# A change to a kernel

A Trainium2 kernel in raw Bass. Each change is traced through the code before it is run; then its result is given, and at the end why.

## The inputs

From the reference program:

~~~python
kernel_name = 'mk_adaln_attn_ffn_d1_seqx_r8_0cfcb1'
~~~

The reference program's inputs, by name, type and shape:

~~~text
x: float32 [8, 128, 128]
cond_1024: float32 [8, 128]
L0_cond_Wx: float32 [128, 128]
L0_cond_Wh: float32 [128, 128]
L0_cond_b: float32 [128]
L0_attn_latent_w: float32 [128, 36]
L0_attn_latent_b: float32 [36]
L0_attn_Wd_w: float32 [16, 128, 36]
L0_attn_Wd_b: float32 [16, 36]
L0_attn_out_w: float32 [576, 128]
L0_attn_out_b: float32 [128]
L0_cond2_conv_b: float32 [128]
L0_cond2_Wp: float32 [128, 128]
L0_cond2_bp: float32 [128]
L0_cond2_Ws: float32 [128, 64]
L0_cond2_bs: float32 [64]
L0_cond2_A_log: float32 [64]
L0_cond2_dt_log: float32 [64]
L0_cond2_Wo: float32 [64, 128]
L0_cond2_bo: float32 [128]
L0_ffn_Wqkv: float32 [6, 128, 3072]
L0_ffn_q_scale: float32 [6, 64]
L0_ffn_k_scale: float32 [6, 64]
L0_ffn_Wo: float32 [6, 1024, 128]
L0_ffn_ln_g: float32 [6, 128]
L0_ffn_ln_b: float32 [6, 128]
L0_ffn_W1: float32 [6, 128, 682]
L0_ffn_b1: float32 [6, 682]
L0_ffn_W2: float32 [6, 341, 128]
L0_ffn_b2: float32 [6, 128]
~~~

## The kernel

This version passes the check below. Parts that the changes do not touch are left out, as marked.

~~~python
from contextlib import ExitStack
import concourse.bass as bass
import numpy as np
from concourse import mybir
ALU = mybir.AluOpType
ACT = mybir.ActivationFunctionType
AX_X = mybir.AxisListType.X
F32 = mybir.dt.float32
BF16 = mybir.dt.bfloat16
F32R = mybir.dt.float32r
I32 = mybir.dt.int32
P = 128
NB = 8
T = 128
D = 128
MASKED = -1e30
AH, AL = 16, 36
ODD = 64
SN = 64
HT_AT = 3
DEPTH, FH, FD, WIN = 6, 16, 64, 32
INNER = FH * FD
# ... lines 23 to 27 left out
BANK = 512
TANH_CLAMP = 7.99881172180175781
SMALL_SQ = float(np.float32(0.0004) * np.float32(0.0004))
TANH_N = (-2.76076847742355e-16, 2.00018790482477e-13, -8.60467152213735e-11, 5.12229709037114e-08,
          1.48572235717979e-05, 6.37261928875436e-04, 4.89352455891786e-03)
TANH_Q = (1.19825839466702e-06, 1.18534705686654e-04, 2.26843463243900e-03, 4.89352518554385e-03)
# ... lines 34 to 42 stand in the diff
RING = 4
def constants():
    half = np.arange(0, FD, 2, dtype=np.float32)
# ... lines 46 to 50 left out
    scale = (base[None, :] ** power[:, None]).astype(np.float32)
    cos, sin = np.cos(freqs), np.sin(freqs)
    rot = [np.concatenate(a, 1) for a in (
        (SCORE_SCALE * cos * scale, SCORE_SCALE * cos * scale), (SCORE_SCALE * sin * scale, -SCORE_SCALE * sin * scale),
        (cos / scale, cos / scale), (sin / scale, -sin / scale))]
# ... lines 56 to 72 left out
def program(nc, A, out):
    ctx = ExitStack()
    with ctx:
        def sb(name, shape, dt=F32):
            return ctx.enter_context(nc.sbuf_tensor(name, shape, dt))
        def sem(name):
            return ctx.enter_context(nc.semaphore(name))
        bank = ctx.enter_context(nc.psum_tensor("bank", [P, 8, BANK], F32))
        eye = sb("eye", [P, P])
# ... lines 82 to 89 left out
        wh = sb("wh", [D, D])
        rnn_b = sb("rnn_b", [D, 1])
# ... lines 92 to 108 left out
        qkv_w = sb("qkv_w", [D, 2, 3 * INNER])
# ... lines 110 to 121 left out
        X = sb("X", [P, NB, D])
# ... lines 123 to 125 left out
        prob = sb("prob", [P, FH * T])
# ... lines 127 to 145 left out
        small = sb("small", [SN, 8])
# ... lines 147 to 173 left out
        def own(which, *shape):
            size, at = int(np.prod(shape)), own_at[which]
            own_at[which] = at + size
            flat = bank[:, OWN_BANKS[which], at:at + size]
            if len(shape) == 1:
                return flat
            names = "abc"[:len(shape)]
            return flat.rearrange("p (%s) -> p %s" % (" ".join(names), " ".join(names)),
# ... lines 182 to 188 stand in the diff
        f_guess = own(0, NB, 3, 4)
        c_upper = sb("c_upper", [P, NB, 3, 3])
# ... lines 191 to 202 left out
        h_now = sb("h_now", [P, NB])
# ... lines 204 to 209 left out
        tri = [tile[:] for tile in (qT, kT)]
        guess_x = b1[:].rearrange("p a n -> p (a n)")[:, 0:NB * (D + 1)].rearrange("p (n k) -> p n k", k=D + 1)
# ... lines 212 to 220 stand in the diff
        in_att = sem("in_att")
        in_gate = sem("in_gate")
# ... lines 223 to 234 left out
        w_split = sem("w_split")
        rnn_op = sem("rnn_op")
# ... lines 237 to 243 stand in the diff
        diag_x_ready = [sem("diag_x%d" % half) for half in range(2)]
        zeros_ready = sem("zeros_ready")
# ... lines 246 to 250 left out
        x_scanned = sem("x_scanned")
        less_guess = sem("less_guess_x")
# ... lines 253 to 255 left out
        sum_ready = [sem("sum_h"), sem("sum_x")]
        h_made = sem("h_made")
        h_static = sem("h_static")
        own_const = sem("own_const")
# ... lines 260 to 267 stand in the diff
        a_kvT = sem("a_kvT")
        a_kn = sem("a_kn")
# ... lines 270 to 352 left out
        def value(eng, x):
            return x if isinstance(x, int) else eng.snap(x)
# ... lines 355 to 364 left out
        def _(sp):
# ... lines 366 to 370 left out
            sp.dma_start(wh[:], A["L0_cond_Wh"]).then_inc(in_rnn, 16)
            sp.dma_start(rnn_b[:], column("L0_cond_b")).then_inc(in_rnn, 16)
# ... lines 373 to 399 left out
            for src, dst in (("L0_ffn_ln_g", ln_g), ("L0_ffn_ln_b", ln_b)):
                sp.dma_start(dst[:], A[src].rearrange("l c -> c l"), allow_slow_non_contiguous=True).then_inc(in_gate, 16)
            def load_layer(layer, half):
# ... lines 403 to 412 left out
                ):
                    sp.dma_start(dst, src).then_inc(in_w, 16)
            def send_diagonals_x(step, slot):
                for d in range(2):
                    src = x_part[d][:, step, :] if isinstance(step, int) else x_part[d][:, bass.ds(step, 1), :].rearrange(
                        "p a n -> p (a n)")
                    dst = bass.AP(ring.tensor, (slot * P * 2 + d) * NB * D, [[2 * NB * D + 1, P], [D, NB], [1, 1]])
                    sp.dma_start(dst, src.unsqueeze(2), allow_slow_non_contiguous=True).then_inc(diag_x_sent, 16)
            def bring_diagonals_x(slot, half):
                rows = slice(4 * half, 4 * half + 4)
                sp.dma_start(diag[1][:, :, rows, :].bitcast(F32), ring[slot][:, :, rows, :]).then_inc(diag_x_ready[half], 16)
# ... lines 424 to 428 left out
            sp.wait_ge(x_split, 1)
# ... lines 430 to 441 left out
            sp.wait_ge(rest_ready[1], 1)
            bring_diagonals_x(1, 0)
            with sp.Fori(0, T // RING) as turn:
                for u in range(RING):
                    t = RING * turn + u
                    sp.wait_ge(rest_ready[1], value(sp, 2 * t + 2))
                    bring_diagonals_x((u + 1) % RING, 1)
                    sp.wait_ge(rest_ready[1], value(sp, 2 * t + 3))
                    bring_diagonals_x((u + 2) % RING, 0)
# ... lines 451 to 458 stand in the diff
            for layer in range(2, DEPTH):
                sp.wait_ge(in_w, LAYER_LOADS * layer)
# ... lines 461 to 466 left out
        def _(pool):
            for tile in (f_add[:], rest_seq, fix_add):
                pool.memset(tile, 0.0)
            pool.memset(xT[:, T:T + 2, :], 0.0)
# ... lines 471 to 477 stand in the diff
            for block_, series in enumerate(BLOCKS):
                if block_ != 1:
# ... lines 480 to 486 left out
            pool.memset(guess_x[:, :, 0:1], OFFSET).then_inc(rnn_const, 1)
# ... lines 488 to 504 left out
            for layer in range(DEPTH):
                for n in range(2):
                    pool.tensor_tensor(rope_l[:, layer, 2 * n:2 * n + 2, :], rope[:, 2 * n:2 * n + 2, :],
                                       qk_scale[:, n, layer, :].unsqueeze(1).to_broadcast([P, 2, FD]), ALU.mult)
            pool.wait_ge(cond_ready, 1)
            for k in range(NB):
                pool.tensor_scalar(conv_w[:, k, :], wp[:], condT[:, k:k + 1], None, ALU.mult)
            def triangle(n, src, half, done):
                rows = slice(4 * half, 4 * half + 4)
                pool.tensor_tensor(tri[n][:, rows, :], upto[:].unsqueeze(1).to_broadcast([P, 4, D]),
                                   src[:, rows].unsqueeze(2).to_broadcast([P, 4, D]), ALU.mult).then_inc(done, 1)
            def place_sums_x(half, count):
# ... lines 517 to 534 stand in the diff
            pool.tensor_scalar(minus_eye, eye[:], -1.0, None, ALU.mult).then_inc(rnn_const, 1)
            pool.wait_ge(xT_sb, 2)
            for half in range(2):
# ... lines 538 to 542 left out
            with pool.Fori(0, T) as t:
                this, two = value(pool, t + 1), value(pool, 2 * t)
                counts = [value(pool, two + n) for n in (1, 2, 3, 4)]
                pool.wait_ge(h_static, this)
                triangle(0, h_now[:], 1, tri_h_second)
                pool.wait_ge(split_h, this)
                diagonal(0, 0, 0, part[:, 0, 0:4], diag_upper_h)
# ... lines 550 to 556 stand in the diff
                    triangle(1, later, half, tri_x)
                pool.wait_ge(x_scanned, this)
                place_sums_x(0, counts[2])
                place_sums_x(1, counts[3])
            pool.wait_ge(h_static, T + 1)
            pool.tensor_copy(hT[:, :, T + HT_AT], h_now[:]).then_inc(h_ready, 1)
            pool.wait_ge(in_att, IN_ATT)
            pool.wait_ge(xT_pe, 2)
            pool.tensor_tensor(x_tok[:], x_tok[:], outb[:].unsqueeze(1).to_broadcast([P, NB, D]),
                               ALU.add).then_inc(pool_up, 1)
# ... lines 567 to 571 left out
            def slot(i, par, new, score, mid, old, ahead):
                def link(ins, semaphore, count):
                    ins.then_inc(semaphore, 1)
                    pool.wait_ge(semaphore, count)
                i = value(pool, i)
                def rotated(c):
# ... lines 578 to 582 left out
                    pool.tensor_tensor(o, c_, s_[:, :, ::-1, :], ALU.add).then_inc(rot_sum, 1)
# ... lines 584 to 591 left out
                def scaled(c):
                    pool.wait_ge(rot_sum, four + (c + 1))
                    pool.tensor_tensor(heads_of(qk[:, c, :], 8), heads_of(qk[:, c, :], 8),
                                       rs[:, c, :].unsqueeze(2).to_broadcast([P, 8, FD]),
                                       ALU.mult).then_inc(qk_ready, 1)
# ... lines 597 to 600 left out
                def add_bias():
                    half = place(pool, i - 2)[2]
                    pool.tensor_tensor(xmb[:, par, :], xm[:, par, :], one(b2, half), ALU.add).then_inc(xmb_ready, 1)
# ... lines 604 to 625 left out
        def _(act):
            act.wait_ge(xT_pe, 2)
            act.copy(xT[:, 0:T, 4:8].rearrange("c t b -> c b t"), heads_of(bank[:, 1, :], 4, T)).then_inc(xT_sb, 1)
            act.wait_ge(bp_pe, 1)
            act.activation(bpc[:], bank[:, 3, 0:1], ACT.Identity, bias=bp[:], scale=1.0).then_inc(bpc_ready, 1)
            def lower_h():
                for n in range(4, 8):
                    ins = act.activation(diag[0][:, 1, n, :], eye[:], ACT.Copy, scale=part[:, 1, n:n + 1])
                ins.then_inc(diag_lower_h[1], 1)
            def triangle_mid():
                for n in (2, 3):
                    ins = act.activation(tri[0][:, n, :], upto[:], ACT.Copy, scale=h_now[:, n:n + 1])
                ins.then_inc(tri_h_mid, 1)
            def take_sums_x(half, count):
                sums_ = bank[:, SUM_BANKS_X[half], :]
                act.wait_ge(sum_ready[1], count)
                act.activation(guess_x[:, 4 * half:4 * half + 4, 1:], sums_.rearrange("p (n k) -> p n k", k=D),
# ... lines 643 to 670 stand in the diff
            act.wait_ge(banks_begun, 1)
            for half in range(2):
# ... lines 673 to 675 left out
            with act.Fori(0, T) as t:
                this, two = value(act, t + 1), value(act, 2 * t)
# ... lines 678 to 694 stand in the diff
                place_rests_x(0, counts[2])
                place_rests_x(1, counts[3])
            def latent(i, par, new, mid, old, ahead):
# ... lines 698 to 700 left out
                def exp(n, sub):
                    act.wait_ge(a_sub, sub)
                    act.activation(prob[:, 1024 * n:1024 * n + 1024], prob[:, 1024 * n:1024 * n + 1024], ACT.Exp,
                                   scale=float(D // AH) ** -0.5).then_inc(a_exp, 1)
                def probs(c):
                    act.wait_ge(a_pT, four + (c - 3))
                    act.copy(probT[:, 4 * c:4 * c + 4, :], heads_of(bank[:, 4 + c % 2, :], 4, T)).then_inc(a_pTe, 1)
                if new:
                    act.wait_ge(a_kv, i + 1)
                    act.activation(kvT[:, par, :], bank[0:ODD + AL, 7, 0:T], ACT.Identity, bias=latb[:],
                                   scale=1.0).then_inc(a_kvT, 1)
                if mid:
                    exp(1, two)
                if new:
                    act.wait_ge(a_kn, i + 1)
                    act.copy(kv[:, par, 0:AL], bank[:, 7, T:T + AL]).then_inc(a_kna, 1)
# ... lines 717 to 719 left out
                if old:
                    act.wait_ge(a_x1T, i - 1)
                    act.copy(x1T[:, par, NB - 1:], bank[:, 1, 0:T]).then_inc(a_x1Te, 1)
# ... lines 723 to 726 left out
                    act.activation(one(gate_c, b), bank[SN:2 * SN, 0, 0:T], ACT.Tanh, bias=bpc[SN:2 * SN, :],
                                   scale=1.0).then_inc(g_pre, 1)
# ... lines 729 to 733 left out
                if mid:
                    for c in (0, 1):
                        act.wait_ge(a_pv, two + (c - 1))
                        act.copy(attT[:, 4 * c:4 * c + 4, :], heads_of(bank[:, 6 + c, :], 4, T)).then_inc(a_zTe, 1)
# ... lines 738 to 743 left out
            act.activation(gate_e[:], gate_e[:], ACT.Exp, scale=-1.0).then_inc(g_a, 1)
            act.wait_ge(g_a, 2)
            act.activation(gate_e[:], gate_e[:], ACT.Ln, bias=1.0).then_inc(g_a, 1)
            def bring(unit, par):
                act.wait_ge(x_ready, unit + 1)
                act.copy(xs[:, par, :], one(X, place(act, unit)[0])).then_inc(xs_ready, 1)
            def shifted(unit, par):
                act.wait_ge(xT_ready, unit + 1)
                act.copy(xsT[0:64, par, :], bank[0:64, 4, 0:T])
                act.copy(xsT[64:128, par, 1:T], bank[64:128, 4, 0:T - 1]).then_inc(xsT_ready, 1)
            def slot(i, par, new, score, mid, old, ahead):
# ... lines 755 to 762 left out
                def values(c):
# ... lines 764 to 766 left out
                    act.copy(v_tok[:, par, 8 * c:8 * c + 8, :], heads_of(bank[:, c, :], 8)).then_inc(v_ready, 1)
                def probs(c):
                    act.wait_ge(pT_ready[c % 2], two + (c // 2 - 3))
                    act.copy(probT[:, 4 * c:4 * c + 4, :], heads_of(bank[:, 4 + c % 2, :], 4, T)).then_inc(
                        pT_copied[c % 2], 1)
                def turned(c):
                    act.wait_ge(qkT_ready[c % 2], two + (c // 2 - 1))
                    dst = (qT, kT)[c % 2]
                    h = 4 * (c // 2)
                    act.copy(dst[:, h:h + 4, :], heads_of(bank[:, 4 + c % 2, :], 4, T)).then_inc(qkT_copied[c % 2], 1)
# ... lines 777 to 790 left out
                def normed():
                    layer = place(act, i - 3)[1]
                    act.wait_ge(xnT_ready, i - 2)
                    act.activation(xnT[:], bank[:, 6, 0:T], ACT.Identity, scale=ln_g[:, bass.ds(layer, 1)],
                                   bias=ln_b[:, bass.ds(layer, 1)]).then_inc(xnT_copied, 1)
# ... lines 796 to 801 left out
                def hidden():
                    act.wait_ge(hgT_ready, i - 2)
                    act.copy(hgT[:, 0:2, :], heads_of(bank[:, 7, 0:2 * T], 2, T))
                    act.copy(hgT[0:FI - 256, 2, :], bank[0:FI - 256, 7, 2 * T:3 * T]).then_inc(hgT_copied, 1)
# ... lines 806 to 852 left out
            act.copy(warm[:], eye[:, 0:2]).then_inc(warm_ready, 1)
# ... lines 854 to 856 left out
        def _(dve):
# ... lines 858 to 875 left out
            count = [0]
            def step(ins):
                count[0] += 1
                ins.then_inc(rnn_op, 1)
                return count[0]
            def after(n):
                dve.wait_ge(rnn_op, n)
            def upper(dst, src):
                return step(dve.tensor_scalar(dst.bitcast(I32), src.bitcast(I32), UPPER, None, ALU.bitwise_and))
            def tt(dst, a, b, op):
# ... lines 886 to 891 stand in the diff
                n_u = upper(part[:, 0, :], h_own)
# ... lines 893 to 910 stand in the diff
            def tanh():
                xc, big, q0_big, xt = (q_tmp[:, n, :] for n in range(4))
                cells = [P, NB, 3, 3]
                n_x = step(dve.tensor_scalar(clamped, pre, TANH_CLAMP, -TANH_CLAMP, ALU.min, ALU.max))
                n_x = step(dve.tensor_scalar(xc, pre, TANH_CLAMP, -TANH_CLAMP, ALU.min, ALU.max))
                after(n_x)
                one_, other = (a.unsqueeze(2).unsqueeze(3).to_broadcast(cells) for a in (clamped, xc))
                n_z = tt(f_keep[:, :, :, 1:4], one_, other, ALU.mult)
                n_w = tt(fix_keep[:, :, :, 1:10:3], one_, other, ALU.mult)
                after(n_z)
                z = f_keep[:, :, 0, 1]
                n_f = step(dve.tensor_tensor_scan(
                    f_guess.rearrange("p n a k -> p (n a k)"), f_keep.rearrange("p n a k -> p (n a k)"),
                    f_add[:].rearrange("p n a k -> p (n a k)"), 0.0, ALU.mult, ALU.add))
# ... lines 925 to 934 left out
                halves = f_part[:].rearrange("p (n a k) c -> p n a k c", a=3, k=3)
                n_h = upper(halves[:, :, :, :, 0], low)
# ... lines 937 to 955 left out
                n_h = upper(quot_part[:, :, 0], nq)
# ... lines 957 to 972 left out
                tt(q_seq[:, :, 0], clamped, fix_trace[:, :, 1, 8], ALU.mult)
                after(tt(q_seq[:, :, 5], nq, fix_trace[:, :, 2, 9], ALU.mult))
                dve.tensor_tensor_scan(
                    q_trace.rearrange("p n k -> p (n k)"), q_keep.rearrange("p n k -> p (n k)"),
                    q_seq[:].rearrange("p n k -> p (n k)"), 0.0, ALU.mult, ALU.add).then_inc(h_made, 1)
# ... lines 978 to 980 left out
            for n, w in enumerate((wh, wx)):
                w_upper = w_tmp[:, n, :]
                after(upper(w_upper, w[:]))
                dve.tensor_copy(w_part[:, n, 0], w_upper)
                dve.tensor_tensor(w_part[:, n, 1], w[:], w_upper, ALU.subtract).then_inc(w_split, 1)
# ... lines 986 to 992 stand in the diff
                dve.sem_clear(rnn_op)
                for u in range(UNROLL):
# ... lines 995 to 1017 stand in the diff
                scores = bank[:, 2:4, :].rearrange("p a (h t) -> p (a h) t", t=T)
                dve.wait_ge(ready, count + 1)
                dve.tensor_reduce(mx[:, n, :], scores, AX_X, ALU.max).then_inc(done_max, 1)
                dve.wait_ge(done_max, count + 1)
                dve.tensor_tensor(prob[:, 1024 * n:1024 * n + 1024].rearrange("p (h t) -> p h t", t=T), scores,
                                  mx[:, n, :].unsqueeze(2).to_broadcast([P, 8, T]), ALU.subtract).then_inc(done_sub, 1)
            def latent(i, par, new, mid, old, ahead):
                i = value(dve, i)
                two = value(dve, 2 * i)
                def normalise_latent(n):
                    rows = prob[:, 1024 * n:1024 * n + 1024].rearrange("p (h t) -> p h t", t=T)
                    count = two + (n - 1)
                    dve.wait_ge(a_exp, count)
                    dve.tensor_reduce(den[:, n, :], rows, AX_X, ALU.add).then_inc(a_den, 1)
                    dve.wait_ge(a_den, count)
                    dve.reciprocal(rden[:, 8 * n:8 * n + 8], den[:, n, :]).then_inc(a_rd, 1)
                    dve.wait_ge(a_rd, count)
                    dve.tensor_tensor(rows, rows, rden[:, 8 * n:8 * n + 8].unsqueeze(2).to_broadcast([P, 8, T]),
                                      ALU.mult).then_inc(a_norm, 1)
                if mid:
                    normalise_latent(0)
                if new:
                    for c in (0, 1):
                        dve.wait_ge(a_q, 2 * i + (c + 1))
                        dve.tensor_tensor(qT[0:ODD + AL, 4 * c:4 * c + 4, :], heads_of(bank[0:ODD + AL, c, :], 4, T),
                                          wdb[:, 4 * c:4 * c + 4].unsqueeze(2).to_broadcast([ODD + AL, 4, T]),
                                          ALU.add).then_inc(a_qT, 1)
# ... lines 1045 to 1049 left out
                if mid:
# ... lines 1051 to 1054 left out
                    dve.tensor_tensor(x1s[:, 1 - par, :], bank[:, 6, 0:D], one(x_tok, j), ALU.add).then_inc(a_x1, 1)
# ... lines 1056 to 1077 left out
            dve.tensor_copy(small[:, 2:3], small[:, 1:2]).then_inc(g_y, 1)
            for c in (0, 1):
                dve.wait_ge(g_out, c + 1)
                dve.tensor_tensor(X[:, 4 * c:4 * c + 4, :], heads_of(bank[:, c, :], 4, D),
                                  bo2[:].unsqueeze(1).to_broadcast([P, 4, D]), ALU.add).then_inc(x_ready, NB // 2)
            def slot(i, par, new, score, mid, old, ahead):
# ... lines 1084 to 1087 left out
                def rotate(c):
# ... lines 1089 to 1092 left out
                    for n, dst in ((0, rot_c), (1, rot_s)):
                        table = rope_l[:, bass.ds(layer, 1), 2 * (c % 2) + n, :]
                        ins = dve.tensor_tensor(heads_of(dst[:, c % 2, :], 8), head, table.to_broadcast([P, 8, FD]),
                                                ALU.mult)
                    ins.then_inc(rot_ready, 1)
                def squares(c):
                    dve.tensor_reduce(ss[:, c, :], heads_of(sq[:, c % 2, :], 8), AX_X, ALU.add).then_inc(ss_ready, 1)
# ... lines 1100 to 1105 left out
                def subtract():
# ... lines 1107 to 1118 left out
                def normalise(n):
                    dve.wait_ge(s_rden[n], i)
                    dve.tensor_tensor(rows_of(n), rows_of(n),
                                      rden[:, 8 * n:8 * n + 8].unsqueeze(2).to_broadcast([P, 8, T]),
                                      ALU.mult).then_inc(p_ready, 1)
                two = value(dve, 2 * i)
                if old:
                    batch_k, _, half_k = place(dve, i - 3)
                    bias = one(b1, half_k)
                    count = value(dve, 2 * i - 5)
                if mid:
                    mine = xm[:, par, :]
                def gate_bias():
                    dve.wait_ge(hg_ready, count)
                    dve.tensor_tensor(gate_in[:], bank[:, 7, 0:FI], bias[:, FI:2 * FI], ALU.add).then_inc(gate_ready, 1)
                def value_bias():
                    dve.wait_ge(hg_ready, count + 1)
                    dve.tensor_tensor(bank[:, 6, 0:FI], bank[:, 6, 0:FI], bias[:, 0:FI], ALU.add).then_inc(val_ready, 1)
                def gated():
                    dve.wait_ge(val_ready, i - 2)
                    dve.wait_ge(gelu_ready, i - 2)
                    dve.tensor_tensor(hg[:], bank[:, 6, 0:FI], gate_g[:], ALU.mult).then_inc(mul_ready, 1)
                def add_attended():
                    dve.wait_ge(o_ready, i - 1)
                    dve.tensor_tensor(mine, bank[:, 6, 0:D], one(X, place(dve, i - 2)[0]), ALU.add).then_inc(xm_ready, 1)
# ... lines 1144 to 1151 left out
                def add_hidden():
                    dve.wait_ge(y_ready, i - 2)
                    dve.wait_ge(xmb_ready, i - 2)
                    dve.tensor_tensor(one(X, batch_k), bank[:, 7, 0:D], xmb[:, 1 - par, :], ALU.add).then_inc(x_ready, 1)
                def norm():
                    dve.wait_ge(rstd_ready, i - 1)
                    dve.tensor_scalar(xn[:, 0:64], mine[:, 0:64], mv[:, 0:1], rstd[:, 1:2], ALU.subtract, ALU.mult)
                    dve.tensor_scalar(xn[:, 64:128], bank[:, 6, 0:64], mv[:, 0:1], rstd[:, 1:2], ALU.subtract,
                                      ALU.mult).then_inc(xn_ready, 1)
# ... lines 1161 to 1198 left out
                if score:
                    normalise(1)
# ... lines 1201 to 1212 stand in the diff
            pe.wait_ge(in_x, 64)
            for half in range(2):
                for b in range(4):
                    ins = pe.transpose(bank[:, half, b * T:(b + 1) * T], x_tok[:, 4 * half + b, :], eye[:])
                ins.then_inc(xT_pe, 1)
            pe.transpose(bank[:, 2, 0:NB], cond[:], eye[0:NB, 0:NB]).then_inc(cond_pe, 1)
            pe.wait_ge(in_const, IN_CONST)
            pe.matmul(bank[:, 3, 0:1], wp[:], conv_b[:], start=True, stop=True).then_inc(bp_pe, 1)
            def times(dst, n, w, d, a, b):
                return pe.matmul(dst, w_part[:, n, w], diag[n][:, d, a:b, :].rearrange("p n k -> p (n k)"),
                                 start=False, stop=True, skip_group_check=True)
            def sums_x(half, count):
                pe.wait_ge(tri_x, count)
# ... lines 1226 to 1236 stand in the diff
                a, b = 4 * half, 4 * half + 4
                at = bank[:, REST_BANKS_X[half], :]
                rows = at.rearrange("p (n k) -> p n k", k=D)
                pe.wait_ge(guessed, count)
                pe.wait_ge(less_guess, count)
                pe.matmul(rows, eye[:], guess_x[:, a:b, 0:D], start=False, stop=True, skip_group_check=True)
# ... lines 1243 to 1246 left out
                ins.then_inc(rest_ready[1], 1)
# ... lines 1248 to 1252 left out
            for bnk in REST_BANKS_X:
                ins = pe.matmul(bank[:, bnk, :], eye[:], x_tok[:, 0:4, :].rearrange("p n k -> p (n k)"), start=True, stop=True)
# ... lines 1255 to 1259 left out
            offset_h()
            with pe.Fori(0, T) as t:
# ... lines 1262 to 1293 stand in the diff
                    ins = pe.transpose(dst[:, m * T:(m + 1) * T], src[:, cols + m * P:cols + (m + 1) * P], eye[:])
                ins.then_inc(done, 1)
            def prob_block(h):
                return 1024 * (h // 8) + 512 * (h % 2) + P * (h % 8 // 2)
            def probs_transposed(c, done):
                for m in range(4):
                    at = prob_block(4 * c + m)
                    ins = pe.transpose(bank[:, 4 + c % 2, m * T:(m + 1) * T], prob[:, at:at + P], eye[:])
                ins.then_inc(done, 1)
            def mask(which):
                for bnk in (2, 3):
                    pe.matmul(bank[:, bnk, :], eye16[:], masks[:, which, :], start=True, stop=True)
            def scores(n, q, k, width, done):
                for m in range(4):
                    for odd in (0, 1):
                        rows = slice(64 * odd, 64 * odd + width)
                        ins = pe.matmul(bank[:, 2 + odd, m * T:(m + 1) * T], q[rows, 4 * n + m, :], k(rows, 4 * n + m),
                                        start=False, stop=True, skip_group_check=True)
                ins.then_inc(done, 1)
            def latent(i, par, new, mid, old, ahead):
# ... lines 1314 to 1330 left out
                if new:
# ... lines 1332 to 1345 left out
                    pe.transpose(bank[:, 7, T:T + ODD + AL], kvT[:, par, :], eye[0:ODD + AL, 0:ODD + AL]).then_inc(
# ... lines 1347 to 1352 left out
                if old:
# ... lines 1354 to 1356 left out
                    pe.transpose(bank[:, 1, 0:T], x1s[:, par, :], eye[:]).then_inc(a_x1T, 1)
# ... lines 1358 to 1387 left out
            pe.wait_ge(pool_up, 3)
            pe.wait_ge(h_ready, T + 1)
# ... lines 1390 to 1396 stand in the diff
            for half in range(2):
                for b in range(4):
# ... lines 1399 to 1401 left out
            def turn(unit, par):
                pe.wait_ge(xs_ready, unit + 1)
                pe.transpose(bank[:, 4, 0:T], xs[:, par, :], eye[:]).then_inc(xT_ready, 1)
            def slot(i, par, new, score, mid, old, ahead):
# ... lines 1406 to 1445 left out
                def all_scores(n):
                    for which in range(2):
                        pe.wait_ge(qkT_copied[which], two + (n - 1))
# ... lines 1449 to 1475 left out
                def turn_normed():
                    pe.wait_ge(xn_ready, i - 2)
                    pe.transpose(bank[:, 6, 0:T], xn[:], eye[:]).then_inc(xnT_ready, 1)
# ... lines 1479 to 1577 left out
~~~

## The check

Each version is built for the chip and then run in the instruction-level simulator with its race detector on. The run must end, and the outputs must be finite and agree with the reference within bounds. A version can fail by a data race, a semaphore race, a deadlock, NaN or inf, wrong values, a read of memory that it has not written, or a refusal by the build. The simulator fills memory that was never written with NaN and refuses most reads of bytes that still belong to an earlier tile.

## Change 1, to the kernel above

~~~diff
--- before.py
+++ after.py
@@ -34,9 +34,10 @@
 BLOCKS = (TANH_N[0:4], TANH_N[3:7], TANH_Q)
 CLEAR = ((0, 0, 0), (0, 2, 5), (0, 3, 8))
 UPPER = -4096
-REST_BANKS_H, REST_BANKS_X = (2, 3), (4, 6)
+REST_BANKS_H, GUESS_BANKS_H, MINUS_BANKS_H = (0, 3), (1, 4), (2, 5)
 SUM_BANKS_X = REST_BANKS_H
-OWN_BANKS = (5, 7)
+REST_BANKS_X = MINUS_BANKS_H
+OWN_BANKS = (6, 7)
 Q_TERMS = 7
 OFFSET = 12.0
 UNROLL = 4
@@ -182,7 +183,7 @@
                                   **dict(zip(names[1:], shape[1:])))
         pre = own(0, NB)
         offset = sb("offset", [P, 2])
-        offset16 = sb("offset16", [1, D + BANK], BF16)
+        offset16 = sb("offset16", [1, 2 * D + BANK], BF16)
         signs = sb("signs", [P, 2])
         f_keep = own(0, NB, 3, 4)
         f_add = sb("f_add", [P, NB, 3, 4])
@@ -212,9 +213,14 @@
         x_part = [tile[:].rearrange("p b c -> p (b c)").rearrange("p (t n) -> p t n", n=NB) for tile in (X, X1)]
         w_tmp = qk[:, 0:2, 0:D]
         minus_eye = qk[:, 2, 0:P]
-        adds = [qkv_w[:, n, :].rearrange("p (n i c) -> p n i c", n=NB, c=3) for n in range(2)]
-        bias_at = [tile[:, :, D - 1, 2] for tile in adds]
-        chain = [qkv_w[:, n, :].rearrange("p (n i) -> p n i", n=NB) for n in range(2)]
+        adds = qkv_w[:, 1, :].rearrange("p (n i c) -> p n i c", n=NB, c=3)
+        bias_at = adds[:, :, D - 1, 2]
+        chain = qkv_w[:, 1, :].rearrange("p (n i) -> p n i", n=NB)
+        guess_h = qkv_w[:, 0, 0:NB * D].rearrange("p (n k) -> p n k", n=NB)
+        def bank_rows(which):
+            return bank[:, which, :].rearrange("p (n k) -> p n k", k=D)
+        minus_h = [bank_rows(which) for which in MINUS_BANKS_H]
+        links_h = [bank[:, first:first + 3, :].rearrange("p c (n k) -> p n k c", k=D) for first in REST_BANKS_H]
         ring = nc.dram_tensor('diag_ring', (RING, P, 2, NB, D), F32, kind='Internal').ap()
         in_x = sem("in_x")
         in_rnn = sem("in_rnn")
@@ -237,7 +243,7 @@
         h_ready = sem("h_ready")
         split_h = sem("split_h")
         x_split = sem("x_split")
-        guess_placed = sem("guess_placed_h")
+        guess_copied = sem("guess_copied_h")
         minus_placed = [sem("minus_placed_h%d" % half) for half in range(2)]
         diag_upper_h = sem("diag_upper_h")
         diag_lower_h = [sem("diag_lower_h%d" % half) for half in range(2)]
@@ -260,8 +266,10 @@
         guessed = sem("guessed_x")
         diff_ready = sem("diff_h")
         rest_ready = [sem("rest_h"), sem("rest_x")]
-        rest_placed = [sem("rest_placed_h"), sem("rest_placed_x")]
-        sum_placed = [sem("sum_placed_h"), sem("sum_placed_x")]
+        rest_placed_x = sem("rest_placed_x")
+        sum_placed_x = sem("sum_placed_x")
+        x_folded = sem("x_folded")
+        h_folded = sem("h_folded")
         a_q = sem("a_q")
         a_qT = sem("a_qT")
         a_kv = sem("a_kv")
@@ -451,8 +459,8 @@
                     sp.wait_ge(diag_x_sent, value(sp, 32 * t + 32 * RING))
                     send_diagonals_x(value(sp, (t + RING) % T), u)
             sp.wait_ge(h_ready, T + 1)
-            sp.wait_ge(rest_placed[1], 2 * T + 2)
-            sp.wait_ge(sum_placed[1], 2 * T + 2)
+            sp.wait_ge(rest_placed_x, 2 * T + 2)
+            sp.wait_ge(sum_placed_x, 2 * T + 2)
             load_layer(0, 0)
             sp.wait_ge(in_w, LAYER_LOADS)
             load_layer(1, 1)
@@ -471,7 +479,8 @@
             pool.memset(offset[:, 0:1], -OFFSET)
             pool.memset(offset[:, 1:2], OFFSET)
             pool.memset(offset16[:, 0:D], 1.0)
-            pool.memset(offset16[:, D:], OFFSET)
+            pool.memset(offset16[:, D:2 * D], -1.0)
+            pool.memset(offset16[:, 2 * D:], OFFSET)
             pool.memset(signs[:, 0:1], 1.0)
             pool.memset(signs[:, 1:2], -1.0).then_inc(rnn_const, 1)
             pool.wait_ge(rnn_const, 1)
@@ -517,18 +526,14 @@
                 rows = slice(4 * half, 4 * half + 4)
                 src = guess_x[:, rows, 1:]
                 pool.wait_ge(guessed, count)
-                pool.tensor_tensor(adds[1][:, rows, :, 1], src,
+                pool.tensor_tensor(adds[:, rows, :, 1], src,
                                    offset[:, 0:1].unsqueeze(2).to_broadcast([P, 4, D]), ALU.add)
-                pool.tensor_scalar(adds[1][:, rows, 0:D - 1, 2], src[:, :, 0:D - 1], -1.0, OFFSET, ALU.mult, ALU.add).then_inc(
-                    sum_placed[1], 1)
+                pool.tensor_scalar(adds[:, rows, 0:D - 1, 2], src[:, :, 0:D - 1], -1.0, OFFSET, ALU.mult, ALU.add).then_inc(
+                    sum_placed_x, 1)
             def diagonal(n, d, half, values, done):
                 rows = slice(4 * half, 4 * half + 4)
                 pool.tensor_tensor(diag[n][:, d, rows, :], eye[:].unsqueeze(1).to_broadcast([P, 4, D]),
                                    values.unsqueeze(2).to_broadcast([P, 4, D]), ALU.mult).then_inc(done, 1)
-            def minus_h(count):
-                pool.wait_ge(guess_placed, count)
-                pool.tensor_tensor(adds[0][:, 0:4, 0:D - 1, 2], adds[0][:, 0:4, 0:D - 1, 1],
-                                   signs[:, 1:2].unsqueeze(2).to_broadcast([P, 4, D - 1]), ALU.mult).then_inc(minus_placed[0], 1)
             def at_step(m):
                 return xT[:, bass.ds(m, 1), :].rearrange("p a n -> p (a n)")
             pool.wait_ge(in_x, 64)
@@ -550,7 +555,6 @@
                 diagonal(0, 1, 0, part[:, 1, 0:4], diag_lower_h[0])
                 diagonal(0, 0, 1, part[:, 0, 4:8], diag_upper_h)
                 pool.tensor_copy(hT[:, :, bass.ds(value(pool, t + HT_AT), 1)].rearrange("p n a -> p (n a)"), h_now[:]).then_inc(h_ready, 1)
-                minus_h(counts[0])
                 later = at_step(value(pool, t + 2))
                 for half in range(2):
                     pool.wait_ge(sum_ready[1], counts[2 + half])
@@ -643,28 +647,19 @@
                                ACT.Identity, bias=offset[:, 1:2], scale=1.0).then_inc(guessed, 1)
                 act.activation(bank[:, REST_BANKS_X[half], :], sums_, ACT.Identity, bias=offset[:, 0:1],
                                scale=-1.0).then_inc(less_guess, 1)
-            def place_guess_h(half, count):
+            def copy_guess_h(half, count):
                 act.wait_ge(sum_ready[0], count)
-                act.activation(adds[0][:, 4 * half:4 * half + 4, :, 1], bank[:, half, :].rearrange("p (n k) -> p n k", k=D),
-                               ACT.Identity, bias=offset[:, 0:1], scale=1.0).then_inc(guess_placed, 1)
+                act.copy(guess_h[:, 4 * half:4 * half + 4, :], bank_rows(GUESS_BANKS_H[half])).then_inc(guess_copied, 1)
             def less_guess_of_h():
-                act.activation(bank[:, REST_BANKS_H[1], :], bank[:, 1, :], ACT.Identity, bias=offset[:, 1:2],
+                act.activation(bank[:, REST_BANKS_H[1], :], bank[:, GUESS_BANKS_H[1], :], ACT.Copy,
                                scale=-1.0).then_inc(less_guess_h, 1)
-            def place_minus_h():
-                act.activation(adds[0][:, 4:8, 0:D - 1, 2],
-                               bank[:, 1, :].rearrange("p (n k) -> p n k", k=D)[:, :, 0:D - 1], ACT.Identity,
-                               bias=offset[:, 1:2], scale=-1.0).then_inc(minus_placed[1], 1)
+            def place_minus_h(half):
+                act.activation(minus_h[half][:, :, 0:D - 1], bank_rows(GUESS_BANKS_H[half])[:, :, 0:D - 1], ACT.Copy,
+                               scale=-1.0).then_inc(minus_placed[half], 1)
             def place_rests_x(half, count):
                 act.wait_ge(rest_ready[1], count)
-                act.copy(adds[1][:, 4 * half:4 * half + 4, :, 0],
-                         bank[:, REST_BANKS_X[half], :].rearrange("p (n i) -> p n i", i=D)).then_inc(rest_placed[1], 1)
-            def place_rests_h(half, count):
-                act.wait_ge(rest_ready[0], count)
-                for m in range(2):
-                    rows = slice(4 * half + 2 * m, 4 * half + 2 * m + 2)
-                    act.copy(adds[0][:, rows, :, 0],
-                             bank[:, REST_BANKS_H[half], 2 * m * D:2 * m * D + 2 * D].rearrange(
-                                 "p (n i) -> p n i", i=D)).then_inc(rest_placed[0], 1)
+                act.copy(adds[:, 4 * half:4 * half + 4, :, 0],
+                         bank[:, REST_BANKS_X[half], :].rearrange("p (n i) -> p n i", i=D)).then_inc(rest_placed_x, 1)
             act.wait_ge(in_x, 64)
             act.wait_ge(rnn_const, 2)
             act.wait_ge(x_split, 1)
@@ -678,17 +673,19 @@
                 counts = [value(act, two + n) for n in (1, 2, 3, 4)]
                 act.wait_ge(h_static, this)
                 triangle_mid()
-                act.wait_ge(less_guess, counts[1])
-                place_guess_h(0, counts[0])
-                place_guess_h(1, counts[1])
-                less_guess_of_h()
                 act.wait_ge(split_h, this)
                 lower_h()
-                place_rests_h(0, counts[0])
-                place_minus_h()
-                place_rests_h(1, counts[1])
-                act.wait_ge(sum_placed[1], counts[1])
-                act.wait_ge(rest_placed[1], counts[1])
+                copy_guess_h(0, counts[0])
+                copy_guess_h(1, counts[1])
+                act.wait_ge(rest_placed_x, counts[1])
+                less_guess_of_h()
+                act.wait_ge(diff_ready, this)
+                act.wait_ge(x_folded, this)
+                place_minus_h(0)
+                act.wait_ge(x_scanned, this)
+                place_minus_h(1)
+                act.wait_ge(sum_placed_x, counts[1])
+                act.wait_ge(rest_placed_x, counts[1])
                 take_sums_x(0, counts[2])
                 take_sums_x(1, counts[3])
                 act.wait_ge(x_scanned, this)
@@ -886,6 +883,8 @@
                 return step(dve.tensor_tensor(dst, a, b, op))
             def open_step(this):
                 dve.wait_ge(h_made, this)
+                if not isinstance(this, int):
+                    dve.wait_ge(h_ready, value(dve, this - 1))
                 dve.tensor_copy(h_now[:], h_own).then_inc(h_static, 1)
                 dve.tensor_tensor(tri[0][:, 0:2, :], upto[:].unsqueeze(1).to_broadcast([P, 2, D]),
                                   h_own[:, 0:2].unsqueeze(2).to_broadcast([P, 2, D]), ALU.mult).then_inc(tri_h_first, 1)
@@ -893,18 +892,20 @@
                 after(n_u)
                 dve.tensor_tensor(part[:, 1, :], h_own, part[:, 0, :], ALU.subtract).then_inc(split_h, 1)
             def difference_h(half, count):
-                sums_ = bank[:, half, :].rearrange("p (n k) -> p n k", k=D)
-                dst = bank[:, REST_BANKS_H[half], :].rearrange("p (n k) -> p n k", k=D)
-                placed = adds[0][:, 4 * half:4 * half + 4, :, 1]
-                dve.wait_ge(guess_placed, count)
-                dve.tensor_scalar(dst[:, :, 0:1], sums_[:, :, 0:1], -1.0, OFFSET, ALU.mult, ALU.add)
-                dve.scalar_tensor_tensor(out=dst[:, :, 1:], in0=sums_[:, :, 0:D - 1], scalar=-OFFSET, in1=placed[:, :, 1:],
-                                         op0=ALU.add, op1=ALU.subtract).then_inc(diff_ready, 1)
-            def fold(n, a, b):
-                return dve.tensor_reduce((pre, bias_at[0])[n][:, a:b], chain[n][:, a:b, :], AX_X, ALU.add)
+                rows = slice(4 * half, 4 * half + 4)
+                dst = bank_rows(REST_BANKS_H[half])
+                dve.wait_ge(guess_copied, count)
+                dve.tensor_scalar(dst[:, :, 0:1], guess_h[:, rows, 0:1], -1.0, None, ALU.mult)
+                dve.tensor_tensor(dst[:, :, 1:], bank_rows(GUESS_BANKS_H[half])[:, :, 0:D - 1], guess_h[:, rows, 1:],
+                                  ALU.subtract).then_inc(diff_ready, 1)
+            def fold_x(half):
+                rows = slice(4 * half, 4 * half + 4)
+                return dve.tensor_reduce(minus_h[half][:, :, D - 1], chain[:, rows, :], AX_X, ALU.add)
+            def fold_h(half):
+                return dve.tensor_reduce(pre[:, 4 * half:4 * half + 4], links_h[half], mybir.AxisListType.XY, ALU.add)
             def placed_x(halves):
-                dve.wait_ge(rest_placed[1], halves)
-                dve.wait_ge(sum_placed[1], halves)
+                dve.wait_ge(rest_placed_x, halves)
+                dve.wait_ge(sum_placed_x, halves)
             def products(dst, a, b):
                 return tt(dst, a.unsqueeze(3).to_broadcast([P, a.shape[1], 2, 2]),
                           b.unsqueeze(2).to_broadcast([P, a.shape[1], 2, 2]), ALU.mult)
@@ -986,7 +987,7 @@
             dve.wait_ge(xT_sb, 2)
             after(upper(x_part[0], xT[:, 0:T, :]))
             dve.tensor_tensor(x_part[1], xT[:, 0:T, :], x_part[0], ALU.subtract).then_inc(x_split, 1)
-            dve.tensor_copy(bias_at[1], rnn_b[:].to_broadcast([P, NB])).then_inc(x_split, 1)
+            dve.tensor_copy(bias_at, rnn_b[:].to_broadcast([P, NB])).then_inc(x_split, 1)
             open_step(1)
             with dve.Fori(0, T // UNROLL) as turn:
                 count[0] = 0
@@ -995,23 +996,17 @@
                     t = UNROLL * turn + u
                     this, two = value(dve, t + 1), value(dve, 2 * t)
                     counts = [value(dve, two + n) for n in (1, 2, 3, 4)]
-                    quarters = [value(dve, 4 * t + n) for n in (1, 2, 3, 4)]
-                    def placed_h(m):
-                        dve.wait_ge(rest_placed[0], quarters[m])
-                        if m % 2 == 0:
-                            dve.wait_ge(minus_placed[m // 2], this)
                     placed_x(counts[0])
-                    n_x = step(fold(1, 0, 4))
+                    fold_x(0).then_inc(x_folded, 1)
                     difference_h(0, counts[0])
                     placed_x(counts[1])
-                    fold(1, 4, 8).then_inc(x_scanned, 1)
-                    after(n_x)
-                    for m in range(4):
-                        placed_h(m)
-                        if m == 2:
-                            dve.wait_ge(x_scanned, this)
-                        n_h = step(fold(0, 2 * m, 2 * m + 2))
-                    after(n_h)
+                    fold_x(1).then_inc(x_scanned, 1)
+                    for half, done in ((0, x_folded), (1, x_scanned)):
+                        dve.wait_ge(done, this)
+                        dve.wait_ge(rest_ready[0], counts[half])
+                        dve.wait_ge(minus_placed[half], this)
+                        fold_h(half).then_inc(h_folded, 1)
+                    dve.wait_ge(h_folded, counts[1])
                     tanh()
                     open_step(value(dve, t + 2))
             def maxima(n, ready, done_max, done_sub, count):
@@ -1201,12 +1196,6 @@
             slots(dve, UNITS, 4, slot)
             dve.wait_ge(a_kept, NB)
             dve.wait_ge(x_ready, NB + UNITS)
-            dve.tensor_reduce(small[:, 0:2], bank[0:SN, 0:3, 0:2 * D].rearrange("p c (n k) -> p n k c", k=D),
-                              mybir.AxisListType.XY, ALU.add)
-            dve.tensor_reduce(small[:, 2:4], bank[0:SN, 0:6:2, 0:2 * D].rearrange("p c (n k) -> p n k c", k=D),
-                              mybir.AxisListType.XY, ALU.add)
-            dve.tensor_reduce(small[:, 4:6], prob[0:SN, 0:6 * D].rearrange("p (c n k) -> p n k c", c=3, k=D),
-                              mybir.AxisListType.XY, ALU.add)
             dve.tensor_tensor(o_fin[:], X[:], X1[:], ALU.add).then_inc(fin_ready, 1)
         @block.tensor
         def _(pe):
@@ -1226,11 +1215,14 @@
                 pe.matmul(bank[:, SUM_BANKS_X[half], :], wx[:], tri[1][:, 4 * half:4 * half + 4, :].rearrange("p n k -> p (n k)"),
                           start=True, stop=True).then_inc(sum_ready[1], 1)
             def offset_h():
-                for half in range(2):
-                    pe.matmul(bank[:, half, :], offset16[:, 0:D], offset16[:, D:], start=True, stop=True,
+                for which in GUESS_BANKS_H:
+                    pe.matmul(bank[:, which, :], offset16[:, 0:D], offset16[:, 2 * D:], start=True, stop=True,
                               skip_group_check=True)
+            def less_offset_h(half):
+                return pe.matmul(bank[:, GUESS_BANKS_H[half], :], offset16[:, D:2 * D], offset16[:, 2 * D:], start=False,
+                                 stop=True, skip_group_check=True)
             def sums_h(half, a, b):
-                return pe.matmul(bank[:, half, (a - 4 * half) * D:(b - 4 * half) * D], wh[:],
+                return pe.matmul(bank[:, GUESS_BANKS_H[half], (a - 4 * half) * D:(b - 4 * half) * D], wh[:],
                                  tri[0][:, a:b, :].rearrange("p n k -> p (n k)"), start=False, stop=True,
                                  skip_group_check=True)
             def rests_x(half, count, landed):
@@ -1262,32 +1254,32 @@
                 this, two = value(pe, t + 1), value(pe, 2 * t)
                 counts = [value(pe, two + n) for n in (1, 2, 3, 4)]
                 landed = value(pe, 16 * t + 32)
-                quarters = [value(pe, 4 * t + n) for n in (2, 4)]
                 pe.wait_ge(tri_h_first, this)
                 sums_h(0, 0, 2)
                 pe.wait_ge(tri_h_mid, this)
-                sums_h(0, 2, 4).then_inc(sum_ready[0], 1)
+                sums_h(0, 2, 4)
+                less_offset_h(0).then_inc(sum_ready[0], 1)
                 pe.wait_ge(tri_h_second, this)
-                sums_h(1, 4, 8).then_inc(sum_ready[0], 1)
+                sums_h(1, 4, 8)
+                less_offset_h(1).then_inc(sum_ready[0], 1)
                 for half in range(2):
                     if half == 0:
                         pe.wait_ge(diff_ready, this)
                     else:
-                        pe.wait_ge(guess_placed, counts[1])
+                        pe.wait_ge(guess_copied, counts[1])
                         pe.wait_ge(less_guess_h, this)
-                        pe.matmul(bank[:, REST_BANKS_H[1], :].rearrange("p (n k) -> p n k", k=D)[:, :, 1:], eye[:],
-                                  adds[0][:, 4:8, 0:D - 1, 1], start=False, stop=True, skip_group_check=True)
+                        pe.matmul(bank_rows(REST_BANKS_H[1])[:, :, 1:], eye[:], guess_h[:, 4:8, 0:D - 1], start=False,
+                                  stop=True, skip_group_check=True)
                     for d, made, count in ((0, diag_upper_h, counts[half]), (1, diag_lower_h[half], this)):
                         pe.wait_ge(made, count)
                         for w in range(2):
                             ins = times(bank[:, REST_BANKS_H[half], :], 0, w, d, 4 * half, 4 * half + 4)
                     ins.then_inc(rest_ready[0], 1)
                 for half in range(2):
-                    pe.wait_ge(rest_placed[0], quarters[half])
+                    pe.wait_ge(h_folded, counts[half])
                     sums_x(half, counts[2 + half])
                 for half in range(2):
                     rests_x(half, counts[2 + half], landed)
-                pe.wait_ge(minus_placed[1], this)
                 offset_h()
             def transposed(dst, src, cols, n, done):
                 for m in range(n):
@@ -1390,7 +1382,7 @@
             pe.wait_ge(bpc_ready, 1)
             pe.wait_ge(diag_x_ready[0], 16 * T + 32)
             pe.wait_ge(diag_x_sent, 32 * (T + RING))
-            pe.wait_ge(rest_placed[1], 2 * T + 2)
+            pe.wait_ge(rest_placed_x, 2 * T + 2)
             pe.wait_ge(tri_h_first, T + 1)
             slots(pe, NB, 3, latent)
             pe.wait_ge(g_y, 1)
~~~

### Trace

**Step 1. The diff in order.**
- Bank map: H rests 0 and 3 (also x sums), H guesses 1 and 4, H minus 2 and 5 (also x rests), own banks 6 and 7.
- `offset16` grows by D bf16 elements for a row of -1.
- `adds`, `bias_at`, `chain` keep only `qkv_w[:, 1]`; `guess_h` takes `qkv_w[:, 0, 0:1024]`; `links_h` views three banks.
- Semaphores: five removed (`guess_placed`, two `rest_placed`, two `sum_placed`), five added (`guess_copied`, `rest_placed_x`, `sum_placed_x`, `x_folded`, `h_folded`).
- SP: renamed waits. Pool: extra memset, `minus_h` function gone.
- ACT: `copy_guess_h`, new `less_guess_of_h`, `place_minus_h` for both halves, no H rest copies.
- DVE: a `h_ready` wait in `open_step`, new `difference_h`, `fold_x`, `fold_h`, end reductions gone.
- PE: `less_offset_h`, moved banks, `h_folded` waits, final `minus_placed` wait gone.

**Step 2. Does the arithmetic keep its meaning?** PE puts 12 into banks 1 and 4 (`start=True`), adds the sums, then adds (-1)(12). K is 1 for both offset matmuls, so the product is exactly -12. The old value was the same offset sum minus 12, taken by ACT. Rest k is g(k-1)-g(k)+p(k). The fold adds rest, +g(k), -g(k), and at k=127 the third element is x plus bias. For k=0 the rest is -g(0)+p(0). The sum telescopes to the same quantity. Half 1 seeds bank 3 with -g, and PE adds `guess_h[:, 4:8, 0:D-1]` at columns 1 onward. The algebra closes.

**Step 3. Reduction shape.** `links_h` is [P,4,128,3] with steps 128, 1, 512 elements; XY leaves [P,4], matching `pre[:, 4*half:4*half+4]`. With c innermost, the nested order equals the old 384-long chain. The Trainium skill does not say in which order a two-axis reduction adds, so a last-bit difference remains a small open risk. The operand spans three PSUM banks in one VectorE read; the advanced page says trn2 can read several banks with one instruction.

**Step 4. Operand legality.** The `difference_h` tensor_tensor takes bank 1 from PSUM and `guess_h` from SBUF, so only one tensor input is in PSUM, the limit on the PSUM page. All PSUM writes by DVE and ACT that the diff adds are fp32. `fold_x` writes [P,4] at column 127 of each row, and `place_minus_h` writes columns 0 to 126, so no element is shared.

**Step 5. Do the matmuls with `start=False` meet set bits?** Banks 1 and 4: `offset_h` starts them each trip. Banks 0 and 3: the previous `sums_x` wrote all 512 columns with `start=True`, and ACT and DVE writes leave bits alone, as the PSUM page states. Banks 2 and 5: the pre-loop `for bnk in REST_BANKS_X` matmul sets them, and nothing in the loop clears them. Trip 0 needs a pre-loop `sums_x`; that call lies in left-out lines, though its count of 2 is implied by `placed_x(2)`.

**Step 6. Trip t=0 by bank.** DVE waits `rest_placed_x` and `sum_placed_x` at 1, so ACT has finished reading banks 0 and 2; `fold_x(0)` writes bank 2. `difference_h` waits `guess_copied` 1, reads 1 and writes 0. Could ACT touch bank 1 then? ACT is at bank 4, and `place_minus_h(0)` comes only after `diff_ready` 1 and `x_folded` 1. `fold_x(1)` writes bank 5 after `rest_placed_x` 2; ACT touches 5 only after `x_scanned` 1. ACT writes bank 3 after `rest_placed_x` 2. PE writes 0 after `diff_ready` 1 and 3 after `less_guess_h` 1. No bank is open to two engines.

**Step 7. Folds and reuse.** `fold_h(0)` waits `x_folded` 1, `rest_ready[0]` 1, `minus_placed[0]` 1, and reads 0 to 2 while PE may use 3 and ACT 4 and 5. `fold_h(1)` waits 2 on rests and reads 3 to 5. PE writes bank 0 after `h_folded` 1 and bank 3 after 2. ACT writes bank 2 in `take_sums_x(0)` after `sum_ready[1]` 3, hence after fold 0; likewise bank 5 after fold 1. `offset_h` overwrites 1 and 4 after `h_folded` 2, which implies both `minus_placed`. The removed PE wait is covered.

**Step 8. Middle and last trips.** At t=63 the fold waits are 127 and 128 and `this` is 64; two `h_folded` increments per trip match. At t=127 they are 255 and 256, with `rest_placed_x` later reaching 258, which is 2T+2. SP's `load_layer(0, 0)` overwrites `guess_h`: it waits `h_ready` 129, which follows `h_static` 129, hence every fold and PE read.

**Step 9. Pool's removed link.** Formerly `minus_placed[0]` came after Pool's copy out of `h_now`. Now `open_step(t+2)` waits `h_ready` t+1, incremented by that copy. `triangle_mid` on ACT reads `h_now` too, but its matmul precedes the guess and the folds. Does the new wait form a cycle? Pool reaches the copy needing only `h_static` and `split_h` at t+1, both from the previous `open_step`, and earlier Pool work. No cycle appears. For `open_step(1)` the wait is skipped.

**Step 10. Deadlock and clears.** ACT waits `diff_ready`, which needs only `guess_copied` 2t+1 and x placements of the previous trip. PE half 1 needs `less_guess_h`, issued before those ACT waits. `rnn_op` loses the fold steps, but `count` counts only remaining steps, and `open_step` awaits its last one before the clear. `h_folded` replaces `after(n_h)` before `tanh` reads `pre`.

**Step 11. Pre-loop bank use.** Bank 2 holds the transposed `cond`, and the pre-loop rest matmul now overwrites bank 2 rather than 4. Is the read of `cond` ordered before it? Lines 1248 to 1252, just before that matmul, are left out, as is the copy itself. Bank 0 is safe: `sums_x` waits `tri_x`, which Pool makes after `xT_sb` 2. Bank 1 in `offset_h` was already so used. Own bank 6 has no PE writer left before `latent`, which follows `tri_h_first` T+1.

**Step 12. Weighing.** No printed line shows a fault. The riskiest new access is `fold_h` reading three shared banks; it is closed by its waits on `done`, `rest_ready[0]`, `minus_placed[half]`, and by PE's `h_folded` wait. What remains is a possible unordered pre-loop write to bank 2, a race if the hidden lines lack a wait, and then reduction order. The forecast is a pass.

Verdict before the run: it passes the check (chance of passing: 74 in 100).

### Result

The version passed the check.

## Why change 1 passed

A near version failed with a data race:

~~~text
RaceCondition: Single-core race (core 0)
WRITE(h_now) without proper synchronization with prior op READ(h_now) which is Pool instruction #94, but this WRITE is only synchronized with Pool instructions through #93.
Prior Instruction I-412 :  PL TensorCopy out=[dt.float32@hT_set:R[Pool_tmp_417][[1056, 128], [132, 8]]] in=[dt.float32@h_now_set:[[8, 128], [1, 8]]]  update:S[h_ready]++1
Current Instruction I-2038 : DVE TensorCopy wait:S[h_made]>=R[DVE_tmp_2035] out=[dt.float32@h_now_set:[[8, 128], [1, 8]]] in=[dt.float32@bank_set+3294:[[4096, 128], [7, 8]]]  update:S[h_static]++1
~~~

From that version to this one:

~~~diff
--- before.py
+++ after.py
@@ -884,4 +884,6 @@
             def open_step(this):
                 dve.wait_ge(h_made, this)
+                if not isinstance(this, int):
+                    dve.wait_ge(h_ready, value(dve, this - 1))
                 dve.tensor_copy(h_now[:], h_own).then_inc(h_static, 1)
                 dve.tensor_tensor(tri[0][:, 0:2, :], upto[:].unsqueeze(1).to_broadcast([P, 2, D]),
~~~

The easiest place to break was `h_now`. Pool's `pool.tensor_copy(hT[...], h_now[:])` with `h_ready` reads it, and the next `open_step` overwrites it with `dve.tensor_copy(h_now[:], h_own)`. Before the change, that copy stood in front of Pool's `minus_h(counts[0])`, which incremented `minus_placed[0]`; the old DVE loop waited on that semaphore before folding, so it also covered the copy. The change moves the minus work to ACT, and no other DVE wait then reaches past the copy: the last Pool work that the H chain needs is `diagonal(0, 0, 1, ...)`, just before it.

The near version lacks only `dve.wait_ge(h_ready, value(dve, this - 1))`. Its message names the Pool TensorCopy that updates `h_ready` as the prior read (#94), the DVE TensorCopy that updates `h_static` as the write, and says the write is synchronized only through #93, one Pool instruction short. With the wait, `open_step(t + 2)` needs `h_ready` at t+1, exactly that trip's copy. No cycle arises, because the copy needs only `h_static` and `split_h` at t+1 and earlier Pool work. The rule is the checker's, shown by the message: a write must be ordered after a prior read on another engine.

On a chip. No chip run of this version is shown, and a pass in the simulator leaves that open.

The trace in hindsight. The forecast was right. Step 9 decided it: it saw that Pool's removed increment of `minus_placed[0]` had ordered Pool's copy and closed the gap with the new `h_ready` wait and its count t+1. It did not walk Pool's earlier work to show that nothing else reaches the copy; the near message supplies that.

Step 10 holds in "needs only `guess_copied` 2t+1 and x placements of the previous trip", though it does not name the same trip's `fold_x(0)`, which stands before `difference_h` on DVE's queue. That fold waits only for x placements, so it adds no condition and no cycle.

Steps 5 and 11 rested on left-out lines for the first `sums_x` and for the order of the `cond` read before bank 2 is written. The pass settles both for the simulator, and step 3's reduction order within the check's bounds.

To carry over. When a change moves work off an engine and drops its semaphore, list the earlier instructions on that queue whose completion the semaphore also covered, and find the wait that now orders each buffer they read before its next overwrite.
